# Feed-forward tiles regrouped 3-3-3-1, the normalized rows moved in the slab, and the routing table built down partitions and transposed into one row

A Trainium2 kernel in raw Bass, reviewed for correctness before it was run.

## The reference

~~~python
import numpy as np
import jax
import jax.numpy as jnp
def _softmax(x, axis=-1):
    return jax.nn.softmax(x, axis=axis)
def _gelu(x):
    return jax.nn.gelu(x, approximate=True)
def _silu(x):
    return jax.nn.silu(x)
def _sigmoid(x):
    return jax.nn.sigmoid(x)
def _layernorm(x, axis=-1, eps=1e-05):
    m = jnp.mean(x, axis=axis, keepdims=True)
    v = jnp.var(x, axis=axis, keepdims=True)
    return (x - m) / jnp.sqrt(v + eps)
def _scatter_add(tgt, idx, src, axis=0):
    return tgt.at[idx].add(src)
def _segment_sum(src, seg, n):
    return jax.ops.segment_sum(src, seg, n)
kernel_name = 'mk_gps_d1_gnn_r8_0d0820'
def setup_inputs(seed: int=0):
    np.random.seed(seed)
    _w = jnp.asarray
    def _rec_inputs():
        import jax
        import jax.numpy as jnp
        _gk = jax.random.key(seed)
        x = -8.776e-05 + 1 * jax.random.normal(jax.random.fold_in(_gk, 1), (1250, 512), jnp.float32)
        src = jax.random.randint(jax.random.fold_in(_gk, 2), (40000,), 0, 1250, jnp.int32)
        dst = jax.random.randint(jax.random.fold_in(_gk, 3), (40000,), 0, 1250, jnp.int32)
        _o = jnp.argsort(dst, stable=True)
        src = src[_o]
        dst = dst[_o]
        return (x, src, dst)
    x, src, dst = _rec_inputs()
    def _L0_gnn_setup():
        import jax, jax.numpy as jnp
        import numpy as np
        N_NODES = 1250
        N_EDGES = 20000
        D_IN = 512
        D_HID = 1024
        key = jax.random.key(seed)
        ks = jax.random.split(key, 8)
        feat = jax.random.normal(ks[0], (N_NODES, D_IN), dtype=jnp.float32)
        W1 = jax.random.normal(ks[1], (D_IN, D_HID), dtype=jnp.float32) * (1.0 / np.sqrt(D_IN))
        b1 = jnp.zeros((D_HID,), dtype=jnp.float32)
        W2 = jax.random.normal(ks[2], (D_HID, D_IN), dtype=jnp.float32) * (1.0 / np.sqrt(D_HID))
        b2 = jnp.zeros((D_IN,), dtype=jnp.float32)
        eps = jnp.zeros((1,), dtype=jnp.float32)
        src = jax.random.randint(ks[3], (N_EDGES,), 0, N_NODES, dtype=jnp.int32)
        dst = jax.random.randint(ks[4], (N_EDGES,), 0, N_NODES, dtype=jnp.int32)
        return {'feat': feat, 'W1': W1, 'b1': b1, 'W2': W2, 'b2': b2, 'eps': eps, 'src': src, 'dst': dst}
    _L0_gnn_all = _L0_gnn_setup()
    _L0_gnn_in = {k: v for k, v in _L0_gnn_all.items() if k in ('W1', 'b1', 'W2', 'b2', 'eps')}
    del _L0_gnn_all
    def _L0_mix_setup():
        import jax, jax.numpy as jnp
        import numpy as np
        HEADS = 8
        DIM_HEAD = 64
        SCALE = DIM_HEAD ** (-0.5)
        key = jax.random.key(seed)
        k1, k2, k3 = jax.random.split(key, 3)
        B, N, D = (2, 512, 512)
        x = jax.random.normal(k1, (B, N, D), dtype=jnp.float32)
        W_qkv = jax.random.normal(k2, (3 * HEADS * DIM_HEAD, D), dtype=jnp.float32) * D ** (-0.5)
        W_out = jax.random.normal(k3, (D, HEADS * DIM_HEAD), dtype=jnp.float32) * (HEADS * DIM_HEAD) ** (-0.5)
        b_out = jnp.zeros((D,), dtype=jnp.float32)
        return {'x': x, 'W_qkv': W_qkv, 'W_out': W_out, 'b_out': b_out}
    _L0_mix_all = _L0_mix_setup()
    _L0_mix_in = {k: v for k, v in _L0_mix_all.items() if k in ('W_qkv', 'W_out', 'b_out')}
    del _L0_mix_all
    def _L0_ffn_setup():
        import jax, jax.numpy as jnp
        import numpy as np
        from jax import lax
        N_EXPERTS = 16
        TOP_K = 2
        D_MODEL = 512
        D_FF = 256
        key = jax.random.key(seed)
        ks = jax.random.split(key, 7)
        s_in = 1.0 / np.sqrt(D_MODEL)
        s_ff = 1.0 / np.sqrt(D_FF)
        x = jax.random.normal(ks[0], (2, 256, D_MODEL), dtype=jnp.float32)
        router_w = jax.random.uniform(ks[1], (N_EXPERTS, D_MODEL), jnp.float32, -s_in, s_in)
        router_b = jax.random.uniform(ks[2], (N_EXPERTS,), jnp.float32, -s_in, s_in)
        w1 = jax.random.uniform(ks[3], (N_EXPERTS, D_FF, D_MODEL), jnp.float32, -s_in, s_in)
        b1 = jax.random.uniform(ks[4], (N_EXPERTS, D_FF), jnp.float32, -s_in, s_in)
        w2 = jax.random.uniform(ks[5], (N_EXPERTS, D_MODEL, D_FF), jnp.float32, -s_ff, s_ff)
        b2 = jax.random.uniform(ks[6], (N_EXPERTS, D_MODEL), jnp.float32, -s_ff, s_ff)
        return {'x': x, 'router_w': router_w, 'router_b': router_b, 'w1': w1, 'b1': b1, 'w2': w2, 'b2': b2}
    _L0_ffn_all = _L0_ffn_setup()
    _L0_ffn_in = {k: v for k, v in _L0_ffn_all.items() if k in ('router_w', 'router_b', 'w1', 'b1', 'w2', 'b2')}
    del _L0_ffn_all
    return {'x': x, 'src': src, 'dst': dst, 'L0_gnn_W1': _L0_gnn_in['W1'], 'L0_gnn_b1': _L0_gnn_in['b1'], 'L0_gnn_W2': _L0_gnn_in['W2'], 'L0_gnn_b2': _L0_gnn_in['b2'], 'L0_gnn_eps': _L0_gnn_in['eps'], 'L0_mix_W_qkv': _L0_mix_in['W_qkv'], 'L0_mix_W_out': _L0_mix_in['W_out'], 'L0_mix_b_out': _L0_mix_in['b_out'], 'L0_ffn_router_w': _L0_ffn_in['router_w'], 'L0_ffn_router_b': _L0_ffn_in['router_b'], 'L0_ffn_w1': _L0_ffn_in['w1'], 'L0_ffn_b1': _L0_ffn_in['b1'], 'L0_ffn_w2': _L0_ffn_in['w2'], 'L0_ffn_b2': _L0_ffn_in['b2']}
def reference(x, src, dst, L0_gnn_W1, L0_gnn_b1, L0_gnn_W2, L0_gnn_b2, L0_gnn_eps, L0_mix_W_qkv, L0_mix_W_out, L0_mix_b_out, L0_ffn_router_w, L0_ffn_router_b, L0_ffn_w1, L0_ffn_b1, L0_ffn_w2, L0_ffn_b2):
    import jax
    import jax.numpy as jnp
    def _L0_gnn_ref(feat, W1, b1, W2, b2, eps, src, dst):
        import jax, jax.numpy as jnp
        import numpy as np
        N_NODES = 1250
        N_EDGES = 20000
        D_IN = 512
        D_HID = 1024
        msgs = feat[src]
        neigh = jax.ops.segment_sum(msgs, dst, num_segments=feat.shape[0])
        rst = (1.0 + eps[0]) * feat + neigh
        h = jnp.maximum(rst @ W1 + b1, 0.0)
        h = h @ W2 + b2
        return h + feat
    def _L0_mix_ref(x, W_qkv, W_out, b_out):
        import jax, jax.numpy as jnp
        import numpy as np
        HEADS = 8
        DIM_HEAD = 64
        SCALE = DIM_HEAD ** (-0.5)
        B, N, D = x.shape
        qkv = jnp.einsum('bnd,ed->bne', x, W_qkv)
        q, k, v = jnp.split(qkv, 3, axis=-1)
        def to_heads(t):
            return t.reshape(B, N, HEADS, DIM_HEAD).transpose(0, 2, 1, 3)
        q, k, v = (to_heads(q), to_heads(k), to_heads(v))
        q = q * SCALE
        qk = jnp.einsum('bhnd,bhmd->bhnm', q, k)
        qk = jax.nn.relu(qk)
        attn = jnp.einsum('bhnm,bhmd->bhnd', qk, v)
        out = attn.transpose(0, 2, 1, 3).reshape(B, N, HEADS * DIM_HEAD)
        return jnp.einsum('bne,de->bnd', out, W_out) + b_out
    def _L0_ffn_ref(x, router_w, router_b, w1, b1, w2, b2):
        import jax, jax.numpy as jnp
        import numpy as np
        from jax import lax
        N_EXPERTS = 16
        TOP_K = 2
        D_MODEL = 512
        D_FF = 256
        B, S, D = x.shape
        xt = x.reshape(-1, D)
        logits = xt @ router_w.T + router_b
        probs = jax.nn.softmax(logits, axis=-1)
        topk_p, topk_i = lax.top_k(probs, TOP_K)
        onehot = jax.nn.one_hot(topk_i, N_EXPERTS, dtype=probs.dtype)
        gates = jnp.sum(onehot * topk_p[..., None], axis=1)
        def expert_step(acc, packed):
            w1e, b1e, w2e, b2e, ge = packed
            h = jax.nn.gelu(xt @ w1e.T + b1e, approximate=False)
            y = h @ w2e.T + b2e
            return (acc + y * ge[:, None], None)
        out, _ = lax.scan(expert_step, jnp.zeros_like(xt), (w1, b1, w2, b2, gates.T))
        return out.reshape(B, S, D)
    xn = _layernorm(x, axis=-1)
    x = x + _L0_gnn_ref(xn, L0_gnn_W1, L0_gnn_b1, L0_gnn_W2, L0_gnn_b2, L0_gnn_eps, src, dst) + _L0_mix_ref(xn[None], L0_mix_W_qkv, L0_mix_W_out, L0_mix_b_out)[0]
    x = x + _L0_ffn_ref(_layernorm(x, axis=-1)[None], L0_ffn_router_w, L0_ffn_router_b, L0_ffn_w1, L0_ffn_b1, L0_ffn_w2, L0_ffn_b2)[0]
    return x
_drawn_inputs = setup_inputs
def setup_inputs(seed=0):
    import zlib
    import numpy as np
    out = dict(_drawn_inputs(seed))
    spreads = {'L0_gnn_b1': (0.0, 2.0), 'L0_gnn_b2': (0.0, 2.0), 'L0_mix_b_out': (0.0, 2.0)}
    factors = {'L0_ffn_router_w': 8.0,
     'L0_ffn_router_b': 26.293,
     'L0_ffn_w1': 8.0,
     'L0_ffn_b1': 55.447,
     'L0_ffn_w2': 8.0,
     'L0_ffn_b2': 64.0}
    for name, (base, spread) in spreads.items():
        noise = np.random.default_rng([zlib.crc32(name.encode()), seed]).standard_normal(out[name].shape)
        drawn = base * np.exp(spread * noise) if base else spread * noise
        out[name] = jnp.asarray(drawn.astype(out[name].dtype))
    for name, factor in factors.items():
        out[name] = (out[name] * factor).astype(out[name].dtype)
    return out
~~~

## The kernel before

This version passed the check below.

Parts that the change does not touch are left out, as marked.

~~~python
from contextlib import ExitStack
import concourse.bass as bass
from concourse import mybir
P = 128
N = 1250
D = 512
NT = 10
LAST = N - (NT - 1) * P
KD = D // P
HEADS, DH = 8, 64
PAIRS = HEADS // 2
BLOCKS = [(0, 418), (418, 416), (834, 416)]
BW = 418
FC_TILES = [range(0, 3), range(3, 6), range(6, 8), range(8, 10)]
LN_GROUPS = NT // 2
NEEDS = [-(-(o + n) // P) for o, n in BLOCKS]
HID = 1024
KH = HID // P
EDGES = 40000
CE = 125
CP = 80
CJ = 4
NC = CP * CJ
WD = 16
NW = NT * P // WD
WPG = P // WD
WCOL = NT * WD
RING = 2
WBUF = 8
OHW = P + WCOL
RW = max(-(-EDGES * WD // (N * CE)) + 1, 1) * OHW
USUAL = [-(-EDGES * max(0, min(WD, N - w * WD)) // (N * CE)) + 1 for w in range(NW)]
FIRST = [sum(USUAL[:w]) for w in range(NW + 1)]
HALVES = [sorted({0, n // 2}) for n in USUAL]
BEFORE = [sum(len(h) for h in HALVES[:w]) for w in range(NW + 1)]
EXP = 16
DFF = 256
KF = DFF // P
EW = KD * DFF + KF * D
MAXT = 2 * N // P + EXP + 5
EPS = 1e-5
SCALE = DH ** -0.5
CAP = NT * P
XS_ROWS = EXP * CAP + 6 * P
FILLS = [range(i * (XS_ROWS // P) // HEADS * P, (i + 1) * (XS_ROWS // P) // HEADS * P) for i in range(HEADS)]
FAR_DOWN = -3.0e38
WHOLE = 12582912.0
FAR = 1000.0
def layer(nc, x, src, dst, wqkv, wo, bo, gw1, gb1, gw2, gb2, geps, rw, rb, ew, eb1, eb2, out):
    f32r = mybir.dt.float32r
    f32, f16, bf16, i32 = mybir.dt.float32, mybir.dt.float16, mybir.dt.bfloat16, mybir.dt.int32
    ALU = mybir.AluOpType
    ACT = mybir.ActivationFunctionType
    X = mybir.AxisListType.X
    xn_rows = nc.dram_tensor("xn_rows", [NT * P, D], f32, kind="Internal").ap()
    xs = nc.dram_tensor("slots", [XS_ROWS, D], f32, kind="Internal").ap()
    with ExitStack() as ctx:
        def sb(name, shape, dt=f32):
            return ctx.enter_context(nc.sbuf_tensor(name, shape, dt))
        def sem(name):
            return ctx.enter_context(nc.semaphore(name))
        SLAB = 198848
        SLAB_AT = -(-nc.sbuf_base // 32) * 32
        arena = sb("arena", [P, SLAB // 4])
        def at(a, shape, parts=P):
            n = 1
            for s in shape:
# ... lines 68 to 76 left out
        A_T, RINGB, VALB = 0, 10240, 24576
        XN, RSTT, SET0 = 27216, 47696, 68176
        SETB = 3 * 4 * N + 120
        TMPK = SET0 + SETB
        SET1 = 88416
        NPB = 2
        RSTB = RINGB + 7680
        SPAREB = RSTB + 4 * D
        QT, KT, VT = 117408, 137408, 157888
        XR = VT + 4 * NT * D
        K32, Q32, VAT = SET0, VT, SET1 + 8192
        PROBS = SET0 + 4 * PAIRS * N
# ... lines 89 to 100 left out
        NCP = NC + max(USUAL)
# ... lines 102 to 121 left out
        W1H = 12288
        w1_hi = [split_tensor(f"w1_hi{k}", W1H + 4 * HID * k if k < 3 else XN + 4 * D * 8, [HID]) for k in range(KD)]
        w1_lo = [split_tensor(f"w1_lo{k}", W1RAW + 4 * HID * k, [HID]) for k in range(KD)]
        rst_hi, rst_lo = ([split_tensor(f"{name}{k}", at_byte + 4 * NT * P * k, [NT * P]) for k in range(KD)]
                          for name, at_byte in (("rst_hi", KT), ("rst_lo", RSTT)))
        w1, w2 = at(W1RAW, [KD, HID]), at(W2RAW, [KH, D])
        w2_lo = split_tensor("w2_lo", W2RAW, [KH, D])
        w2_hi = split_tensor("w2_hi", VT, [KH, D])
        HB = 3 * P
        h_hi = split_tensor("h_hi", HHI, [KH, HB])
        h_lo = split_tensor("h_lo", HHI + 4 * KH * HB, [KH, HB])
        h_32 = at(HHI + 4 * KH * HB, [KH, HB])
        xr = at(VT + NT * D * 4, [NT, D])
        x2n_t = at(VT + NT * D * 4 - 4096, [2, KD, P])
        x2n = at(XN, [NT, D])
        E_BASE = 16384 // 4
        def expert_at(e):
            return E_BASE + (EXP - 1 - e) * EW
        S = 4 * (E_BASE + EXP * EW)
        xg = at(S, [2, D])
        xg_t = at(S + 4096, [2, KD, P])
        hg_t = at(S + 8192, [2, KF, P])
        y_sb = at(S + 10240, [2, D])
        yg = at(0, [2, NT, D])
        def small(k, *shape):
            return at(640 * k, list(shape))
        logits, prob, tmp, oh1, oh2, rank, gates = (small(k, NT, EXP) for k in range(7))
        red, red2, red3, top_e, sums_red, sums_red2 = (at(4480 + 40 * k, [NT]) for k in range(6))
        total, ntile, tstart, tend, skip = (at(4736 + 64 * k, [EXP]) for k in range(5))
        tef, tsum = at(5120, [MAXT]), at(5280, [MAXT])
        many = at(5440, [EXP, NT])
        cum = at(6080, [EXP, EXP])
        tcmp = at(7104, [MAXT, EXP])
        tskip = at(9664, [MAXT, EXP])
        gates_t = at(S + 14336, [NT * P], parts=EXP)
        w1_now = at(S + 19456, [2, KD * DFF])
        ident = sb("ident", [P, P])
        spare_col = sb("spare_col", [CE, 2, 1])
        spare_f = sb("spare_f", [CE, 4])
        spare_i = sb("spare_i", [CE, 1], i32)
        bias_b2, bias_bo = sb("bias_b2", [P, D]), sb("bias_bo", [P, D])
        iota16 = sb("iota16", [P, WCOL], f16)
        tri = sb("tri", [P, P], bf16)
# ... lines 165 to 169 left out
        first5 = sb("first5", [CP, CJ])
        last5 = sb("last5", [CP, CJ])
        mincol = sb("mincol", [NW, 2])
        minrow = sb("minrow", [1, 2 * NW])
        bounds = sb("bounds", [1, NW, 2], i32)
        extras = sb("extras", [1, NW // 2], i32)
        valid = sb("valid", [P, NT])
        einv = sb("einv", [P, EXP])
        thr = sb("thr", [P, NT])
        tidx = sb("tidx", [P, MAXT])
        below = sb("below", [P, EXP, EXP])
        eps_c = sb("eps_c", [P, 1])
        eps1 = sb("eps1", [P, 1])
        b1 = sb("b1", [P, KH])
        rw_sb = sb("rw_sb", [P, KD, EXP])
        rb_sb = sb("rb_sb", [P, EXP])
        b2_sb = sb("b2_sb", [EXP, D])
        eb1_sb = sb("eb1_sb", [P, EXP * KF])
        ebase = sb("ebase", [P, EXP])
        seen = sb("seen", [P, EXP], bf16)
        seen_f = sb("seen_f", [P, EXP])
        tbase = sb("tbase", [P, MAXT], i32)
        stats = sb("stats", [P, NT, 6])
        mv = sb("mv", [P, NT, 2])
        std = sb("std", [P, NT])
        rstd = sb("rstd", [P, NT])
        gate = sb("gate", [P, 2, NT])
        slot = sb("slot", [P, 2, NT], i32)
        te = sb("te", [P, MAXT], i32)
        lies_at = sb("lies_at", [P, MAXT], i32)
        npair = sb("npair", [P, 1], i32)
        bank = [ctx.enter_context(nc.psum_tensor(f"bank{i}", [P, 512], f32)) for i in range(8)]
        AV, AW, NB = 4, (5, 7), 6
        def window_at(w):
            return bank[AW[w // 2 % 2]][:, w % 2 * WCOL:w % 2 * WCOL + WCOL]
        x_in = [sem(f"x_in{i}") for i in range(LN_GROUPS)]
        edges_in, bias_in, b1_in, rw_in, rb_in, b2_in, eps_in = (
            sem(s) for s in ("edges_in", "bias_in", "b1_in", "rw_in", "rb_in", "b2_in", "eps_in"))
        wk_in, wq_in, wv_in, w1_in, w2_in, wo_in, eb1_in = (sem(s) for s in ("wk_in", "wq_in", "wv_in", "w1_in", "w2_in", "wo_in", "eb1_in"))
        ew_in = [sem(f"ew_in{e}") for e in range(EXP)]
# ... lines 210 to 228 left out
            sem(s) for s in ("qk_ps", "p0_ready", "p1_ready", "av_step", "av_saved"))
        v_saved = sem("v_saved")
        q_split, k_split = sem("q_split"), sem("k_split")
        out_ps, out_added = sem("out_ps"), sem("out_added")
        w2_hi_ready, w2_lo_ready = sem("w2_hi_ready"), sem("w2_lo_ready")
        wo_hi_ready, wo_lo_ready, o_hi_ready = (sem(n) for n in ("wo_hi_ready", "wo_lo_ready", "o_hi_ready"))
        w1_hi_ready, w1_lo_ready, rst_hi_ready, rst_lo_ready = (
            sem(n) for n in ("w1_hi_ready", "w1_lo_ready", "rst_hi_ready", "rst_lo_ready"))
        hid_ps, hid_hi, hid_lo = sem("hid_ps"), sem("hid_hi"), sem("hid_lo")
        mix_ps, x2_ready = sem("mix_ps"), sem("x2_ready")
        var2_ready, std2_ready, x2n_ready, x2nt_ps, x2nt_saved, logit_ps = (
            sem(s) for s in ("var2_ready", "std2_ready", "x2n_ready", "x2nt_ps", "x2nt_saved", "logit_ps"))
        shifted_ready, exp_ready, mask_ready, rank_ps, slots_ready, route_ready = (
            sem(s) for s in ("shifted_ready", "exp_ready", "mask_ready", "rank_ps", "slots_ready", "route_ready"))
        gates_ready, gt_ps, gt_saved, gb_ps, gb_added = (
            sem(s) for s in ("gates_ready", "gt_ps", "gt_saved", "gb_ps", "gb_added"))
        scattered, w_ready = sem("scattered"), sem("w_ready")
        xg_in = [sem(f"xg_in{i}") for i in range(2)]
        xgt_ps = [sem(f"xgt_ps{i}") for i in range(2)]
# ... lines 248 to 256 left out
        def rows(t):
            return LAST if t == NT - 1 else P
        projections = ([(which, 0, b) for b in range(len(BLOCKS)) for which in ("k", "q")]
                       + [(which, p, b) for p in range(1, PAIRS) for which in ("k", "q") for b in range(len(BLOCKS))])
        turned_before = [[t for t in range(NEEDS[b - 1] if b else 0, NEEDS[b])] if (which, p) == ("k", 0) else []
                         for which, p, b in projections]
        NPROJ = len(projections)
        steps = [(p, b, t) for p in range(PAIRS) for b in range(len(BLOCKS)) for t in range(NT)]
        NS = len(steps)
        NM = PAIRS * len(BLOCKS)
        NPRE = NPROJ + NT
        HIGH_FROM = 8
        PREP, FROM, EARLY = 4, 8, 16
        EVERY = 1.675
# ... lines 271 to 297 left out
        def _(sp):
            xv = x[0:(NT - 1) * P, :].rearrange("(t p) d -> p t d", p=P)
            def tiles_of_x(i, landed):
                sp.dma_start(xr[:, 2 * i:min(2 * i + 2, NT - 1), :],
                             xv[:, 2 * i:min(2 * i + 2, NT - 1), :]).then_inc(landed, 16)
            def columns_of_w(i, landed):
                sp.dma_start(w_qkv[:, (i + 1) % 3, :, :], wqkv[:, :, i * D:(i + 1) * D]).then_inc(landed, 16)
# ... lines 305 to 319 left out
            for i, fill in enumerate(FILLS):
                sp.wait_ge(qk_ps, 1 + i * NS // len(FILLS))
                sp.dma_start(xs[fill.start:fill.stop, :].rearrange("(t p) d -> p t d", p=P),
                             zeros.unsqueeze(1).to_broadcast([P, len(fill) // P, D])).then_inc(zero_filled, 16)
                if i == 5:
                    sp.dma_start(w_o[:, :, :], wo).then_inc(wo_in, 16)
            def expert(e):
                sp.dma_start(arena[:, expert_at(e):expert_at(e) + EW], ew[e]).then_inc(ew_in[e], 16)
            def rows_of(i):
                return xs[bass.ds(sp.value_load(tbase[0:1, bass.ds(i, 1)], min_val=0, max_val=XS_ROWS - P), P), :]
# ... lines 330 to 338 left out
            sp.dma_start(w2[:, :, :], gw2).then_inc(w2_in, 16)
            sp.wait_ge(hid_ps, KH * len(FC_TILES))
            for e in (0, 9, 10, 11, EXP - 1):
                expert(e)
# ... lines 343 to 364 left out
        def _(pool):
# ... lines 366 to 387 left out
            link(pool.memset(tri[:, :], 1.0))
            link(pool.affine_select(out=tri[:, :], in_=tri[:, :], compare_op=ALU.is_ge, fill=0.0,
                                    base=-1, pattern=[[1, P]], channel_multiplier=-1))
            link(pool.memset(valid[:, :], 1.0))
            link(pool.affine_select(out=valid[:, NT - 1:NT], in_=valid[:, NT - 1:NT], compare_op=ALU.is_ge,
                                    fill=0.0, base=LAST - 1, pattern=[[0, 1]], channel_multiplier=-1))
            link(pool.memset(below[:, :, :], 1.0))
            link(pool.affine_select(out=below[:, :, :], in_=below[:, :, :], compare_op=ALU.is_ge, fill=0.0,
                                    base=-1, pattern=[[1, EXP], [-1, EXP]], channel_multiplier=0))
            link(pool.memset(ones[:, :], 1.0))
            def ramp(t, pattern, base=0, per_partition=0):
                link(pool.iota(t, pattern=pattern, base=base, channel_multiplier=per_partition,
                               allow_small_or_imprecise_dtypes=True))
            ramp(iota16[:, :], [[1, WCOL]])
            ramp(win_idx[:, :], [[1, NW]])
            ramp(chunk_idx[:, :], [[1, CJ]], 0, CJ)
            ramp(chunk_neg[:, :], [[-1, CJ]], 0, -CJ)
            ramp(einv[:, :], [[-1, EXP]], EXP)
            ramp(thr[:, :], [[P, NT]])
            ramp(tidx[:, :], [[1, MAXT]])
            ramp(ebase[:, :], [[CAP, EXP]])
            pool.sem_inc(consts_ready, 1)
            pool.wait_ge(bias_in, 32)
            link(pool.tensor_tensor(bias_b2[:, :], bias_b2[:, :], bias_bo[:, :], ALU.add))
            pool.sem_inc(bias_ready, 1)
            pool.wait_ge(edge_ps, 1)
            link(pool.memset(zeros, 0.0))
            pool.sem_inc(zeros_ready, 1)
            def split_pair(p):
                pool.wait_ge(proj_saved, 6 * (p + 1))
                for hi, lo, of, ready in ((k_hi, k_lo, k_t, k_split), (q_hi, q_lo, q_t, q_split)):
                    link(pool.tensor_copy(hi[p][:, :], of[:, p, :]))
                    link(pool.tensor_tensor(lo[p][:, :], of[:, p, :], hi[p][:, :].bitcast(f32), ALU.subtract))
                    pool.sem_inc(ready, 1)
            def window_columns(w):
                if w == 0:
# ... lines 424 to 435 left out
            def link_spare(ins):
                ins.then_inc(spare_chain, 1)
                pool.reg_add(links, links, 1)
                pool.wait_ge(spare_chain, pool.snap(links, min_val=1, max_val=16 * NW * NC))
                pool.sem_inc(spare_waited, 1)
            def spare_chunks(w):
                both = pool.value_load(extras[0:1, w // 2:w // 2 + 1], min_val=0, max_val=2 * NC)
# ... lines 443 to 446 left out
            def spare_window(w):
                extra = pool.value_load(bounds[0:1, w, 1:2], min_val=0, max_val=NC)
                with pool.If(extra > 0):
# ... lines 450 to 452 left out
                    with pool.Fori(0, extra):
                        pool.wait_ge(spare_used, pool.snap(pairs, min_val=0, max_val=NW * NC) + 1)
                        pool.sem_inc(spare_waited, 1)
                        link_spare(pool.tensor_copy(
                            spare_col[:, :, :], edge_cols[:, :, bass.ds(pool.snap(chunk, min_val=0, max_val=NC - 1), 1)]))
# ... lines 458 to 469 left out
                        pool.indirect_dma_start(
                            out=spare_rows, out_offset=None, in_=xn_rows,
                            in_offset=bass.IndirectOffsetOnAxis(ap=spare_i[:, :], axis=0)).then_inc(spare_in, 16)
                        pool.tensor_scalar(spare_to, iota16[0:CE, 0:P], to, None, ALU.is_equal).then_inc(spare_ready, 1)
                        pool.reg_add(pairs, pairs, 1)
                        pool.reg_add(chunk, chunk, 1)
                    pool.wait_ge(spare_ready, pool.snap(pairs, min_val=1, max_val=NW * NC))
                    pool.sem_inc(spare_waited, 1)
            for _, what, i in sorted([(start(max(w - 4, 0)), "cols", w) for w in range(NW)]
                                     + [(6 * (p + 1) + 0.5, "split", p) for p in range(PAIRS)]
# ... lines 480 to 484 left out
            for t in (8, 9) + tuple(range(8)):
                r = rows(t)
                pool.wait_ge(base_in[t // 2], 48 if t // 2 == LN_GROUPS - 1 else 32)
                pool.tensor_tensor(xr[0:r, t, :], xr[0:r, t, :], xn[0:r, t, :], ALU.add).then_inc(base_ready, 1)
            pool.wait_ge(zero_filled, 16 * HEADS)
            for t in range(NT):
                pool.wait_ge(slots_ready, 1 + sum(1 for tiles in FC_TILES if tiles[-1] < t))
                for k in range(2):
                    pool.indirect_dma_start(
                        out=xs, out_offset=bass.IndirectOffsetOnAxis(ap=slot[0:rows(t), k, t:t + 1], axis=0),
                        in_=x2n[0:rows(t), t, :], in_offset=None).then_inc(scattered, 16)
            pool.wait_ge(xg_in[1], 16)
            pool.wait_ge(mix_ps, NT)
            late = [3, 4, 5, 6, 7, 8, 12, 13, 14]
            def load_next():
                e = late.pop(0)
                pool.dma_start(arena[:, expert_at(e):expert_at(e) + EW], ew[e]).then_inc(ew_in[e], 16)
            load_next()
            load_next()
# ... lines 504 to 521 left out
        def _(act):
# ... lines 523 to 603 left out
            def exponents(f):
                tt = slice(FC_TILES[f][0], FC_TILES[f][-1] + 1)
                act.wait_ge(shifted_ready, f + 1)
                act.activation(prob[:, tt, :], logits[:, tt, :], ACT.Exp).then_inc(exp_ready, 1)
# ... lines 608 to 611 left out
            for f, tiles in enumerate(FC_TILES):
                n = min(N, tiles[-1] * P + P) - tiles[0] * P
                if tiles[0]:
                    act.wait_ge(mix_ps, tiles[0])
                for m in range(KH):
                    if tiles[0] == 0:
                        act.activation(w2_hi[:, m, :], w2[:, m, :], copy).then_inc(w2_hi_ready, 1)
                    act.wait_ge(hid_ps, g + 1)
                    act.activation(h_32[:, m, 0:n], bank[g % 4][:, 0:n], ACT.Relu, bias=b1[:, m:m + 1])
                    act.activation(h_hi[:, m, 0:n], bank[g % 4][:, 0:n], ACT.Relu,
                                   bias=b1[:, m:m + 1]).then_inc(hid_hi, 1)
                    g += 1
                    if tiles[0] and m == 5:
                        exponents(f - 1)
                for t in tiles:
                    act.wait_ge(var2_ready, t + 1)
                    act.activation(std[:, t:t + 1], std[:, t:t + 1], ACT.Sqrt).then_inc(std2_ready, 1)
                    act.wait_ge(x2nt_ps, t + 1)
                    if t >= 2:
                        act.wait_ge(logit_ps, t - 1)
                    act.activation(x2n_t[:, t % 2, :, :], bank[6][:, :].rearrange("p (k n) -> p k n", k=KD),
                                   copy).then_inc(x2nt_saved, 1)
            act.wait_ge(mix_ps, NT)
            for e in range(1, 3):
                act.dma_start(arena[:, expert_at(e):expert_at(e) + EW], ew[e]).then_inc(ew_in[e], 16)
            exponents(len(FC_TILES) - 1)
            for tiles in FC_TILES[:-1]:
                for t in tiles:
                    act.wait_ge(gt_ps, t + 1)
# ... lines 641 to 664 left out
        def _(dve):
# ... lines 666 to 670 left out
            def spread(i):
                dve.wait_ge(x_in[i], 32 if i == LN_GROUPS - 1 else 16)
                if i == LN_GROUPS - 1:
                    dve.wait_ge(xpad_ready, 1)
# ... lines 675 to 682 left out
            for i in range(LN_GROUPS):
# ... lines 684 to 687 left out
                for t in (2 * i, 2 * i + 1):
                    dve.tensor_scalar(xn[:, t, :], xr[:, t, :], mv[:, t, 0:1], rstd[:, t:t + 1],
                                      ALU.subtract, ALU.mult).then_inc(xn_ready, 1)
            dve.wait_ge(edges_in, 32)
            dve.wait_ge(consts_ready, 2)
# ... lines 693 to 702 left out
            dve.scalar_tensor_tensor(out=val_f, in0=val_f, scalar=float(WD), in1=off_i,
                                     op0=ALU.mult, op1=ALU.add).then_inc(edge_ready, 1)
            for jj in range(CJ):
                dve.tensor_scalar(marks[:, 0, :, jj], win_idx[:, :], last5[:, jj:jj + 1], FAR, ALU.is_gt, ALU.mult)
# ... lines 707 to 713 left out
            link(last)
            dve.tensor_reduce(marks2, marks.rearrange("p a w j -> p (a w) j"), X, ALU.min).then_inc(marks_ready, 1)
            dve.wait_ge(mins_ps, 1)
            dve.tensor_reduce(mincol[:, :], bank[AW[0]][0:NW, 0:2 * CP].rearrange("w (a p) -> w a p", a=2), X,
                              ALU.min).then_inc(mincol_ready, 1)
            dve.wait_ge(min_ps, 1)
            link(dve.tensor_copy(minrow[:, :], bank[NB][0:1, 0:2 * NW]))
# ... lines 721 to 746 left out
            def do(what, i, half=0):
                if what == "window":
# ... lines 749 to 752 left out
                    if i >= RING:
                        dve.wait_ge(onehots_used, FIRST[i - RING] + min(k0 + n, USUAL[i - RING]))
                    hot = ring[:, i % RING * RW + k0 * OHW:i % RING * RW + (k0 + n) * OHW].rearrange(
                        "p (k c) -> p k c", c=OHW)
# ... lines 757 to 763 left out
                else:
# ... lines 765 to 769 left out
                    dve.scalar_tensor_tensor(out=rst, in0=xn_lo[i][:, :].bitcast(f32), scalar=eps1[:, 0:1],
                                             in1=rst, op0=ALU.mult, op1=ALU.add).then_inc(rst_ready, 1)
            for turn in range(FROM, NPRE):
                if HIGH_FROM < turn <= HIGH_FROM + NT:
# ... lines 774 to 808 left out
            def add_out(t):
                r = rows(t)
                dve.wait_ge(base_ready, min(t + 3, NT))
                dve.wait_ge(bias_ready, 1)
                link(dve.tensor_tensor(xr[0:r, t, :], xr[0:r, t, :], bias_b2[0:r, :], ALU.add))
# ... lines 814 to 870 left out
            def tally(f):
# ... lines 872 to 875 left out
                link(dve.tensor_copy(seen[:, :], seen_f[:, :]))
            def weigh(f):
                tiles = FC_TILES[f]
                n, tt = len(tiles), slice(tiles[0], tiles[-1] + 1)
                pr = prob[:, tt, :]
                dve.wait_ge(exp_ready, f + 1)
                link(dve.tensor_reduce(red2[:, tt], pr, X, ALU.add))
                link(dve.reciprocal(red3[:, tt], red2[:, tt]))
                link(dve.tensor_tensor(pr, pr, over_e(red3[:, tt], n), ALU.mult))
                dve.tensor_reduce(gate[:, 0, tt], pr, X, ALU.max)
                link(dve.tensor_tensor(tmp[:, tt, :], pr, oh2[:, tt, :], ALU.mult))
                dve.tensor_reduce(gate[:, 1, tt], tmp[:, tt, :], X, ALU.add)
                mask_v = mask16[:, tiles[0] * EXP:(tiles[-1] + 1) * EXP].rearrange("p (t e) -> p t e", e=EXP)
                link(dve.tensor_tensor(gates[:, tt, :], pr, mask_v, ALU.mult))
                dve.sem_inc(gates_ready, 1)
            dve.wait_ge(out_added, NT)
            g = 0
            for f, tiles in enumerate(FC_TILES):
                n = min(N, tiles[-1] * P + P) - tiles[0] * P
                for m in range(KH):
                    if tiles[0] == 0:
                        dve.wait_ge(w2_hi_ready, m + 1)
                        dve.scalar_tensor_tensor(out=w2_lo[:, m, :], in0=w2[:, m, :], scalar=1.0, in1=w2_hi[:, m, :].bitcast(f32),
                                                 op0=ALU.mult, op1=ALU.subtract).then_inc(w2_lo_ready, 1)
                    dve.wait_ge(hid_hi, g + 1)
                    dve.tensor_tensor(h_lo[:, m, 0:n], h_32[:, m, 0:n], h_hi[:, m, 0:n].bitcast(f32),
                                      ALU.subtract).then_inc(hid_lo, 1)
                    g += 1
                    if f and m == 4:
                        pick(f - 1)
                    if f and m == 7:
                        place(f - 1)
                        tally(f - 1)
                        weigh(f - 1)
                for t in tiles:
                    r = rows(t)
                    dve.wait_ge(mix_ps, t + 1)
                    link(dve.tensor_tensor(xr[0:r, t, :], xr[0:r, t, :], bank[4 + t % 2][0:r, :], ALU.add))
                    dve.sem_inc(x2_ready, 1)
                    link(dve.bn_stats(stats[:, t, :], xr[:, t, :]))
                    link(dve.bn_aggr(mv[:, t, :], stats[:, t, :]))
                    dve.tensor_scalar_add(std[:, t:t + 1], mv[:, t, 1:2], EPS).then_inc(var2_ready, 1)
                    dve.wait_ge(std2_ready, t + 1)
                    link(dve.reciprocal(rstd[:, t:t + 1], std[:, t:t + 1]))
                    dve.tensor_scalar(x2n[:, t, :], xr[:, t, :], mv[:, t, 0:1], rstd[:, t:t + 1],
                                      ALU.subtract, ALU.mult).then_inc(x2n_ready, 1)
            pick(len(FC_TILES) - 1)
            place(len(FC_TILES) - 1)
            link(dve.tensor_copy(total, bank[7][:, 2 * NT * EXP:2 * NT * EXP + EXP]))
            link(dve.tensor_tensor(many, total.unsqueeze(2).to_broadcast([P, EXP, NT]),
                                   thr[:, :].unsqueeze(1).to_broadcast([P, EXP, NT]), ALU.is_gt))
            link(dve.tensor_reduce(ntile, many, X, ALU.add))
            dve.tensor_scalar(skip, ntile, float(-P), float(CAP), ALU.mult, ALU.add)
            link(dve.tensor_tensor(cum, ntile.unsqueeze(1).to_broadcast([P, EXP, EXP]), below[:, :, :], ALU.mult))
            link(dve.tensor_reduce(tstart, cum, X, ALU.add))
            link(dve.tensor_tensor(tend, tstart, ntile, ALU.add))
            dve.tensor_scalar(red2[:, 0:1], tend[:, EXP - 1:EXP], 1.0, None, ALU.add)
            link(dve.tensor_tensor(tcmp, tidx[:, :].unsqueeze(2).to_broadcast([P, MAXT, EXP]),
                                   tend.unsqueeze(1).to_broadcast([P, MAXT, EXP]), ALU.is_ge))
            dve.tensor_reduce(tef, tcmp, X, ALU.add)
            dve.tensor_copy(npair[:, :], red2[:, 0:1])
            link(dve.tensor_tensor(tskip, tcmp, skip.unsqueeze(1).to_broadcast([P, MAXT, EXP]), ALU.mult))
            dve.tensor_scalar(te[:, :], tef, float(EXP - 1), None, ALU.min)
            dve.tensor_single_scalar(npair[:, :], npair[:, :], 1, op=ALU.arith_shift_right)
            link(dve.tensor_reduce(tsum, tskip, X, ALU.add))
            dve.tensor_scalar(lies_at[:, :], te[:, :], float(-EW), float(expert_at(0)), ALU.mult, ALU.add)
            link(dve.scalar_tensor_tensor(out=tbase[:, :], in0=tidx[:, :], scalar=float(P), in1=tsum,
                                          op0=ALU.mult, op1=ALU.add))
            dve.sem_inc(route_ready, 1)
            weigh(len(FC_TILES) - 1)
            for a in range(2):
                dve.sem_inc(y_saved[a], 1)
                dve.sem_inc(y_stored[a], 16)
            def take_w1(a, i):
                e = dve.value_load(te[0:1, bass.ds(i, 1)], min_val=0, max_val=EXP - 1)
                lies = dve.value_load(lies_at[0:1, bass.ds(i, 1)], min_val=expert_at(EXP - 1), max_val=expert_at(0))
                dve.wait_ge(w_ready, e + 1)
                dve.tensor_copy(w1_now[:, a, :], arena[:, bass.ds(lies, KD * DFF)]).then_inc(w1_ready[a], 1)
            for a in range(2):
                take_w1(a, a)
            n = dve.value_load(npair[0:1, 0:1], min_val=1, max_val=(MAXT - 3) // 2)
            with dve.Fori(0, n) as j:
                for a in range(2):
# ... lines 959 to 964 left out
            for t in range(NT):
# ... lines 966 to 972 left out
                dve.scalar_tensor_tensor(out=xr[0:r, t, :], in0=yg[0:r, 1, t, :], scalar=gate[0:r, 1, t:t + 1],
                                         in1=xr[0:r, t, :], op0=ALU.mult, op1=ALU.add).then_inc(res_ready, 1)
        @block.tensor
        def _(pe):
# ... lines 977 to 1127 left out
            for t in range(NT):
                r = rows(t)
                pe.wait_ge(av_saved, NM - len(BLOCKS) + sum(1 for o, n in BLOCKS if o < t * P + r))
                if t >= 8:
                    pe.wait_ge(out_added, t - 7)
                for p in range(PAIRS):
                    for i, (o, w) in enumerate(((o_hi, w_o_hi), (o_hi, w_o_lo), (o_lo, w_o_hi))):
                        ins = pe.matmul(bank[(5 + t) % 8][0:r, :], o[p][:, t * P:t * P + r], w[p][:, :],
                                        start=(p == 0 and i == 0), stop=(p == PAIRS - 1 and i == 2))
                ins.then_inc(out_ps, 1)
            def mix(t, first, hidden):
                r = rows(t)
                c = (t - first) * P
                if t >= 2:
                    pe.wait_ge(x2_ready, t - 1)
                for m in range(KH):
                    if t == first:
                        pe.wait_ge(hid_lo, hidden + m + 1)
                    for i, (h, w) in enumerate(((h_hi, w2_hi[:, m, :]), (h_lo, w2_hi[:, m, :]), (h_hi, w2_lo[:, m, :]))):
                        ins = pe.matmul(bank[4 + t % 2][0:r, :], h[:, m, c:c + r], w,
                                        start=(m == 0 and i == 0), stop=(m == KH - 1 and i == 2))
                ins.then_inc(mix_ps, 1)
            def turn_x2n(t):
                pe.wait_ge(x2n_ready, t + 1)
                if t:
                    pe.wait_ge(x2nt_saved, t)
                for k in range(KD):
                    ins = pe.transpose(bank[6][:, k * P:(k + 1) * P], x2n[:, t, k * P:(k + 1) * P], ident[:, :])
                ins.then_inc(x2nt_ps, 1)
            def route(t):
                pe.wait_ge(x2nt_saved, t + 1)
                f = sum(1 for tiles in FC_TILES if tiles[-1] < t)
                if f and t == FC_TILES[f][0]:
                    pe.wait_ge(slots_ready, f)
                for k in range(KD):
                    ins = pe.matmul(bank[7][:, t * EXP:(t + 1) * EXP], x2n_t[:, t % 2, k, :], rw_sb[:, k, :],
                                    start=(k == 0), stop=(k == KD - 1))
                ins.then_inc(logit_ps, 1)
            def ranks(f):
                def ahead(to, of, mask, start, stop):
                    return pe.matmul(bank[7][:, to * EXP:(to + 1) * EXP], of[:, :], mask, start=start, stop=stop,
# ... lines 1169 to 1185 left out
            for f, tiles in enumerate(FC_TILES):
                o = tiles[0] * P
                n = min(N, tiles[-1] * P + P) - o
                for m in range(KH):
                    if g < 4:
                        pe.wait_ge(out_added, 4 + g)
                    else:
                        pe.wait_ge(hid_hi, g - 3)
                    if g == 0 or g == KH // 2:
                        pe.wait_ge(w1_lo_ready, KD if g == 0 else 2 * KD)
                    for k in range(KD):
                        for i, (w, r) in enumerate(((w1_hi, rst_hi), (w1_hi, rst_lo), (w1_lo, rst_hi))):
                            ins = pe.matmul(bank[g % 4][:, 0:n], w[k][:, m * P:(m + 1) * P], r[k][:, o:o + n],
                                            start=(k == 0 and i == 0), stop=(k == KD - 1 and i == 2))
                    ins.then_inc(hid_ps, 1)
                    g += 1
                    if o and m == 1:
                        turn_x2n(tiles[0] - 1)
                        route(tiles[0] - 2)
                    if o and m == 3:
                        route(tiles[0] - 1)
                    if o and m == 6:
                        ranks(f - 1)
                pe.wait_ge(w2_lo_ready, KH)
                pe.wait_ge(out_added, NT)
                for t in tiles:
                    mix(t, tiles[0], g - KH)
                    if t - 1 in tiles:
                        turn_x2n(t - 1)
                    if t - 2 in tiles:
                        route(t - 2)
            route(NT - 2)
            turn_x2n(NT - 1)
            route(NT - 1)
            ranks(len(FC_TILES) - 1)
            def turn_rows(a):
                for k in range(KD):
                    ins = pe.transpose(bank[4 + a][:, k * P:(k + 1) * P], xg[:, a, k * P:(k + 1) * P], ident[:, :])
                ins.then_inc(xgt_ps[a], 1)
            def turn_gates(f):
                pe.wait_ge(gates_ready, f + 1)
                for t in FC_TILES[f]:
                    if t >= 2:
                        pe.wait_ge(gt_saved, t - 1)
                    pe.transpose(bank[t % 2][0:EXP, 0:P], gates[:, t, :], ident[:, :]).then_inc(gt_ps, 1)
            for f in range(len(FC_TILES) - 1):
                turn_gates(f)
            pe.wait_ge(x2_ready, NT)
            for a in range(2):
                pe.wait_ge(xg_in[a], 16)
                turn_rows(a)
            turn_gates(len(FC_TILES) - 1)
            pe.wait_ge(gt_saved, NT)
            pe.wait_ge(route_ready, 1)
            n = pe.value_load(npair[0:1, 0:1], min_val=1, max_val=(MAXT - 3) // 2)
            with pe.Fori(0, n) as j:
                e = [pe.value_load(te[0:1, bass.ds(2 * j + a, 1)], min_val=0, max_val=EXP - 1) for a in range(2)]
                lies = [pe.value_load(lies_at[0:1, bass.ds(2 * j + a, 1)], min_val=expert_at(EXP - 1),
                                      max_val=expert_at(0)) for a in range(2)]
# ... lines 1245 to 1273 left out
def kernel(x, src, dst, L0_gnn_W1, L0_gnn_b1, L0_gnn_W2, L0_gnn_b2, L0_gnn_eps, L0_mix_W_qkv, L0_mix_W_out,
# ... lines 1275 to 1293 left out
    args = [nc.dram_tensor(k, a.shape, mybir.dt.from_np(a.dtype), kind="ExternalInput").ap() for k, a in arrays.items()]
    out = nc.dram_tensor("out", (N, D), mybir.dt.float32, kind="ExternalOutput").ap()
# ... lines 1296 to 1299 left out
~~~

## The change

The last feed-forward group shrinks to the single tile 9. Less work then stands between the final hidden matmuls and the expert loop, and the ranks of tiles 6 to 8 overlap with `mix(9)`. `x2n` moves down to `VALB` so that tile 8's normalized rows can be written while `w1_hi[3]` is still needed. The per-tile routing values are computed with one routing tile per partition, on [40,16] operands instead of [128,40,16]. Three PE transposes then turn them into a one-row int32 table for register loads, and `weigh` for the third group is deferred until after the table.

~~~diff
--- before.py
+++ after.py
@@ -10,9 +10,9 @@
 HEADS, DH = 8, 64
 PAIRS = HEADS // 2
 BLOCKS = [(0, 418), (418, 416), (834, 416)]
 BW = 418
-FC_TILES = [range(0, 3), range(3, 6), range(6, 8), range(8, 10)]
+FC_TILES = [range(0, 3), range(3, 6), range(6, 9), range(9, 10)]
 LN_GROUPS = NT // 2
 NEEDS = [-(-(o + n) // P) for o, n in BLOCKS]
 HID = 1024
 KH = HID // P
@@ -132,9 +132,9 @@
         h_lo = split_tensor("h_lo", HHI + 4 * KH * HB, [KH, HB])
         h_32 = at(HHI + 4 * KH * HB, [KH, HB])
         xr = at(VT + NT * D * 4, [NT, D])
         x2n_t = at(VT + NT * D * 4 - 4096, [2, KD, P])
-        x2n = at(XN, [NT, D])
+        x2n = at(VALB, [NT, D])
         E_BASE = 16384 // 4
         def expert_at(e):
             return E_BASE + (EXP - 1 - e) * EW
         S = 4 * (E_BASE + EXP * EW)
@@ -147,13 +147,14 @@
             return at(640 * k, list(shape))
         logits, prob, tmp, oh1, oh2, rank, gates = (small(k, NT, EXP) for k in range(7))
         red, red2, red3, top_e, sums_red, sums_red2 = (at(4480 + 40 * k, [NT]) for k in range(6))
         total, ntile, tstart, tend, skip = (at(4736 + 64 * k, [EXP]) for k in range(5))
-        tef, tsum = at(5120, [MAXT]), at(5280, [MAXT])
+        tef, tsum = at(5120, [1], parts=MAXT), at(5280, [1], parts=MAXT)
+        cols = at(5360, [3], parts=MAXT)
         many = at(5440, [EXP, NT])
         cum = at(6080, [EXP, EXP])
-        tcmp = at(7104, [MAXT, EXP])
-        tskip = at(9664, [MAXT, EXP])
+        tcmp = at(7104, [EXP], parts=MAXT)
+        tskip = at(9664, [EXP], parts=MAXT)
         gates_t = at(S + 14336, [NT * P], parts=EXP)
         w1_now = at(S + 19456, [2, KD * DFF])
         ident = sb("ident", [P, P])
         spare_col = sb("spare_col", [CE, 2, 1])
@@ -175,9 +176,9 @@
         extras = sb("extras", [1, NW // 2], i32)
         valid = sb("valid", [P, NT])
         einv = sb("einv", [P, EXP])
         thr = sb("thr", [P, NT])
-        tidx = sb("tidx", [P, MAXT])
+        tidx = sb("tidx", [MAXT, 1])
         below = sb("below", [P, EXP, EXP])
         eps_c = sb("eps_c", [P, 1])
         eps1 = sb("eps1", [P, 1])
         b1 = sb("b1", [P, KH])
@@ -187,18 +188,17 @@
         eb1_sb = sb("eb1_sb", [P, EXP * KF])
         ebase = sb("ebase", [P, EXP])
         seen = sb("seen", [P, EXP], bf16)
         seen_f = sb("seen_f", [P, EXP])
-        tbase = sb("tbase", [P, MAXT], i32)
+        table = sb("table", [1, 3, MAXT], i32)
+        te, lies_at, tbase = (table[:, c, :] for c in range(3))
         stats = sb("stats", [P, NT, 6])
         mv = sb("mv", [P, NT, 2])
         std = sb("std", [P, NT])
         rstd = sb("rstd", [P, NT])
         gate = sb("gate", [P, 2, NT])
         slot = sb("slot", [P, 2, NT], i32)
-        te = sb("te", [P, MAXT], i32)
-        lies_at = sb("lies_at", [P, MAXT], i32)
-        npair = sb("npair", [P, 1], i32)
+        npair = sb("npair", [1, 1], i32)
         bank = [ctx.enter_context(nc.psum_tensor(f"bank{i}", [P, 512], f32)) for i in range(8)]
         AV, AW, NB = 4, (5, 7), 6
         def window_at(w):
             return bank[AW[w // 2 % 2]][:, w % 2 * WCOL:w % 2 * WCOL + WCOL]
@@ -234,9 +234,9 @@
         wo_hi_ready, wo_lo_ready, o_hi_ready = (sem(n) for n in ("wo_hi_ready", "wo_lo_ready", "o_hi_ready"))
         w1_hi_ready, w1_lo_ready, rst_hi_ready, rst_lo_ready = (
             sem(n) for n in ("w1_hi_ready", "w1_lo_ready", "rst_hi_ready", "rst_lo_ready"))
         hid_ps, hid_hi, hid_lo = sem("hid_ps"), sem("hid_hi"), sem("hid_lo")
-        mix_ps, x2_ready = sem("mix_ps"), sem("x2_ready")
+        mix_ps, x2_ready, table_ready, table_ps = (sem(n) for n in ("mix_ps", "x2_ready", "table_ready", "table_ps"))
         var2_ready, std2_ready, x2n_ready, x2nt_ps, x2nt_saved, logit_ps = (
             sem(s) for s in ("var2_ready", "std2_ready", "x2n_ready", "x2nt_ps", "x2nt_saved", "logit_ps"))
         shifted_ready, exp_ready, mask_ready, rank_ps, slots_ready, route_ready = (
             sem(s) for s in ("shifted_ready", "exp_ready", "mask_ready", "rank_ps", "slots_ready", "route_ready"))
@@ -403,9 +403,9 @@
             ramp(chunk_idx[:, :], [[1, CJ]], 0, CJ)
             ramp(chunk_neg[:, :], [[-1, CJ]], 0, -CJ)
             ramp(einv[:, :], [[-1, EXP]], EXP)
             ramp(thr[:, :], [[P, NT]])
-            ramp(tidx[:, :], [[1, MAXT]])
+            ramp(tidx[:, :], [[0, 1]], 0, 1)
             ramp(ebase[:, :], [[CAP, EXP]])
             pool.sem_inc(consts_ready, 1)
             pool.wait_ge(bias_in, 32)
             link(pool.tensor_tensor(bias_b2[:, :], bias_b2[:, :], bias_bo[:, :], ALU.add))
@@ -620,9 +620,9 @@
                     act.activation(h_32[:, m, 0:n], bank[g % 4][:, 0:n], ACT.Relu, bias=b1[:, m:m + 1])
                     act.activation(h_hi[:, m, 0:n], bank[g % 4][:, 0:n], ACT.Relu,
                                    bias=b1[:, m:m + 1]).then_inc(hid_hi, 1)
                     g += 1
-                    if tiles[0] and m == 5:
+                    if tiles[0] and m == (KH - 1 if f == len(FC_TILES) - 1 else 5):
                         exponents(f - 1)
                 for t in tiles:
                     act.wait_ge(var2_ready, t + 1)
                     act.activation(std[:, t:t + 1], std[:, t:t + 1], ACT.Sqrt).then_inc(std2_ready, 1)
@@ -900,14 +900,16 @@
                     dve.wait_ge(hid_hi, g + 1)
                     dve.tensor_tensor(h_lo[:, m, 0:n], h_32[:, m, 0:n], h_hi[:, m, 0:n].bitcast(f32),
                                       ALU.subtract).then_inc(hid_lo, 1)
                     g += 1
-                    if f and m == 4:
+                    short = f == len(FC_TILES) - 1
+                    if f and m == (KH - 1 if short else 4):
                         pick(f - 1)
-                    if f and m == 7:
+                    if f and m == KH - 1:
                         place(f - 1)
                         tally(f - 1)
-                        weigh(f - 1)
+                        if not short:
+                            weigh(f - 1)
                 for t in tiles:
                     r = rows(t)
                     dve.wait_ge(mix_ps, t + 1)
                     link(dve.tensor_tensor(xr[0:r, t, :], xr[0:r, t, :], bank[4 + t % 2][0:r, :], ALU.add))
@@ -929,20 +931,23 @@
             link(dve.tensor_tensor(cum, ntile.unsqueeze(1).to_broadcast([P, EXP, EXP]), below[:, :, :], ALU.mult))
             link(dve.tensor_reduce(tstart, cum, X, ALU.add))
             link(dve.tensor_tensor(tend, tstart, ntile, ALU.add))
             dve.tensor_scalar(red2[:, 0:1], tend[:, EXP - 1:EXP], 1.0, None, ALU.add)
-            link(dve.tensor_tensor(tcmp, tidx[:, :].unsqueeze(2).to_broadcast([P, MAXT, EXP]),
-                                   tend.unsqueeze(1).to_broadcast([P, MAXT, EXP]), ALU.is_ge))
-            dve.tensor_reduce(tef, tcmp, X, ALU.add)
-            dve.tensor_copy(npair[:, :], red2[:, 0:1])
-            link(dve.tensor_tensor(tskip, tcmp, skip.unsqueeze(1).to_broadcast([P, MAXT, EXP]), ALU.mult))
-            dve.tensor_scalar(te[:, :], tef, float(EXP - 1), None, ALU.min)
-            dve.tensor_single_scalar(npair[:, :], npair[:, :], 1, op=ALU.arith_shift_right)
+            link(dve.tensor_scalar(tcmp, tend[0:MAXT, :], tidx[:, :], None, ALU.is_le))
+            link(dve.tensor_reduce(tef, tcmp, X, ALU.add))
+            link(dve.tensor_tensor(tskip, tcmp, skip[0:MAXT, :], ALU.mult))
+            dve.tensor_scalar(cols[:, 0:1], tef, float(EXP - 1), None, ALU.min)
             link(dve.tensor_reduce(tsum, tskip, X, ALU.add))
-            dve.tensor_scalar(lies_at[:, :], te[:, :], float(-EW), float(expert_at(0)), ALU.mult, ALU.add)
-            link(dve.scalar_tensor_tensor(out=tbase[:, :], in0=tidx[:, :], scalar=float(P), in1=tsum,
+            dve.tensor_scalar(cols[:, 1:2], cols[:, 0:1], float(-EW), float(expert_at(0)), ALU.mult, ALU.add)
+            link(dve.scalar_tensor_tensor(out=cols[:, 2:3], in0=tidx[:, :], scalar=float(P), in1=tsum,
                                           op0=ALU.mult, op1=ALU.add))
+            dve.sem_inc(table_ready, 1)
+            link(dve.tensor_copy(npair[:, :], red2[0:1, 0:1]))
+            link(dve.tensor_single_scalar(npair[:, :], npair[:, :], 1, op=ALU.arith_shift_right))
+            dve.wait_ge(table_ps, 1)
+            link(dve.tensor_copy(table[:, :, :], bank[2][0:1, 0:3 * MAXT].rearrange("p (c n) -> p c n", c=3)))
             dve.sem_inc(route_ready, 1)
+            weigh(len(FC_TILES) - 2)
             weigh(len(FC_TILES) - 1)
             for a in range(2):
                 dve.sem_inc(y_saved[a], 1)
                 dve.sem_inc(y_stored[a], 16)
@@ -1140,8 +1145,10 @@
                 c = (t - first) * P
                 if t >= 2:
                     pe.wait_ge(x2_ready, t - 1)
                 for m in range(KH):
+                    if t == NT - 1 and m == 5:
+                        ranks(len(FC_TILES) - 2)
                     if t == first:
                         pe.wait_ge(hid_lo, hidden + m + 1)
                     for i, (h, w) in enumerate(((h_hi, w2_hi[:, m, :]), (h_lo, w2_hi[:, m, :]), (h_hi, w2_lo[:, m, :]))):
                         ins = pe.matmul(bank[4 + t % 2][0:r, :], h[:, m, c:c + r], w,
@@ -1198,14 +1205,15 @@
                             ins = pe.matmul(bank[g % 4][:, 0:n], w[k][:, m * P:(m + 1) * P], r[k][:, o:o + n],
                                             start=(k == 0 and i == 0), stop=(k == KD - 1 and i == 2))
                     ins.then_inc(hid_ps, 1)
                     g += 1
-                    if o and m == 1:
+                    short = f == len(FC_TILES) - 1
+                    if o and m == (3 if short else 1):
                         turn_x2n(tiles[0] - 1)
                         route(tiles[0] - 2)
-                    if o and m == 3:
+                    if o and m == (6 if short else 3):
                         route(tiles[0] - 1)
-                    if o and m == 6:
+                    if o and m == 6 and not short:
                         ranks(f - 1)
                 pe.wait_ge(w2_lo_ready, KH)
                 pe.wait_ge(out_added, NT)
                 for t in tiles:
@@ -1213,12 +1221,15 @@
                     if t - 1 in tiles:
                         turn_x2n(t - 1)
                     if t - 2 in tiles:
                         route(t - 2)
-            route(NT - 2)
             turn_x2n(NT - 1)
             route(NT - 1)
             ranks(len(FC_TILES) - 1)
+            pe.wait_ge(table_ready, 1)
+            for c in range(3):
+                ins = pe.transpose(bank[2][0:1, c * MAXT:(c + 1) * MAXT], cols[:, c:c + 1], ident[0:MAXT, 0:MAXT])
+            ins.then_inc(table_ps, 1)
             def turn_rows(a):
                 for k in range(KD):
                     ins = pe.transpose(bank[4 + a][:, k * P:(k + 1) * P], xg[:, a, k * P:(k + 1) * P], ident[:, :])
                 ins.then_inc(xgt_ps[a], 1)
~~~

## The check

The check is the build for the chip, then a run in the instruction-level simulator with its race detector on. The run must end, and the outputs must be finite and agree with the reference within bounds. The ways it can end:

A. it passes
B. a data race: two accesses to the same memory (SBUF, PSUM or DRAM) that nothing orders, a PSUM bank conflict among them
C. a semaphore race: a wait that different increments can meet, or an increment or clear that is not ordered with a wait and can change what the wait sees
D. deadlock or hang: instructions wait on each other for ever, whether the build finds the cycle, the simulator stops, or the run times out
E. NaN or inf turns up in an output or on the way
F. wrong values: finite, but they differ from the reference by more than the check allows
G. a read of memory that was never written or still holds another tile's data, or an access out of bounds
H. the build refuses the kernel: no space, an operand or instruction that the hardware rules do not allow, or a check of the builder such as low-precision accumulation
I. the chip stops the program with an error

## The review, before the run

**Slab addresses.** `x2n` now spans 24576 to 45056, and `w1_hi[0..2]` end at exactly 24576. `w1_hi[3]` occupies `XN + 4 * D * 8` = 43600 to 47696.
- Tile 8 is now written before the hidden matmuls of group 3 have all run. It lies at 40960 to 43008, clear of `w1_hi[3]`; at the old address it would have overwritten it.
- Tile 9 (43008 to 45056) overlaps `w1_hi[3]`, but it is written after `mix_ps` reaches 10, so after every hidden matmul.
- Expert 15 ends at 24576. Experts 12, 13 and 14 overlap `x2n` as before. Pool loads them after `xg_in[1]`, and that gather should follow the scatters.

**Least trusted place.** The newly used bytes are 24576 to 27216. Their earlier owner is in lines left out.
- Edge columns or `val_f` there would be safe. Their readers precede the aggregation, and `add_out` waits for `base_ready` up to 10.
- If `zeros` lay there, SP's fill DMAs would read it while DVE writes `x2n[:, 0, :]`. The only visible wait on `zero_filled` is on Pool. Nothing shown places `zeros` there, and 22528 to 24576 would hold it too.

**PE order, group 3.** Hidden matmuls g=24 to 27 need `hid_hi` 21 to 24, all from group 2.
- ACT is then blocked on `x2nt_ps` 9, which `turn_x2n(8)` at m=3 supplies. m=3 is the last place that works, because g=28 needs `hid_hi` 25.
- `route(7)` needs `x2nt_saved` 8, and `route(8)` at m=6 needs 9. Both arrive.
- Turns and routes 0 to 9 are each issued once. The dropped `route(NT - 2)` is now the m=6 call.

**Ranks inside `mix(9)`.** PE needs `hid_lo` 25 to 29, then `mask_ready` 3 from `pick(2)`. DVE runs `pick(2)` after `hid_lo` 32, and it needs `logit_ps` 9, already given. `place(2)` needs `rank_ps` 3, which PE supplies before it resumes m=5. ACT's `exponents(2)` comes after `hid_hi` 32. There is no cycle. The open accumulation is in bank 5 and the ranks write bank 7, so the zero regions are separate.

**Bank 7.** `route(9)` satisfies `t == FC_TILES[f][0]` with f=3 and waits for `slots_ready` 3, after `place(2)` has read the ranks. `ranks(3)` waits for `mask_ready` 4.

**Bank 2.** The last ACT read of it (g=30) is ordered by `hid_hi`, DVE, `table_ready`, PE. DVE reads after `table_ps`, and PE reuses the bank only after `route_ready`.

**Table arithmetic.** `tend <= tidx` equals the old `tidx >= tend`.
- `cols[:, 0:1]` is complete before `cols[:, 1:2]` reads it, because the linked `tsum` reduction stands between them. The last link covers columns 1 and 2 before `table_ready`.
- `expert_at(0)` is 34816 and rows stay below 21248, so the values are exact in fp32.
- Three blocks of 40 fit in 120 columns. The existing one-row `minrow` read from PSUM is a precedent for a [1, n] result.
- `cols` at 5360 to 5372 lies between `tsum` and `many` at 5440. `tidx` is ready behind `consts_ready`.

**Late `weigh(2)`.** It touches tiles 6 to 8 only. `red2[:, 0:1]` is overwritten for the table, but tile 0 was weighed earlier. `gates_ready` still rises in group order, and `turn_gates(2)` comes after PE has supplied `table_ps`.

**Shapes.** Group 2 has n=384 = `HB`; group 3 has n=98 = `LAST`. `mix(9)` reads columns 0 to 98. One-tile reductions are [P,1,16] and valid. The table takes 480 bytes, as the three old arrays did, and all register loads already used partition 0.

Chances: A 74%, B 12%, C 1%, D 4%, E 1%, F 3%, G 2%, H 3%, I 0%.

Forecast: A

## The result

The version passed the check. It also gave the right result on a Trainium2 chip.

## An earlier try

An earlier version of this change failed with a data race:

~~~text
RaceCondition: Single-core race (core 0)
WRITE(arena) without proper synchronization with prior op READ(w1_hi3_97) which is PE instruction #2572, but this WRITE is only synchronized with PE instructions through #2557.
Prior Instruction I-22534 :  PE Matmult out=[dt.float32@bank0_set:[[512, 128], [1, 98]]] in=[dt.float32r@rst_lo3_109_set+1152:[[1280, 128], [1, 98]], dt.float32r@w1_hi3_97_set:[[1024, 128], [1, 128]]] start_tensor_calc=False stop_tensor_calc=False tile_size=(128, 128) tile_position=(0, 0) 
Current Instruction I-15634 : DVE TensorScalarPtr wait:S[dve_chain]>=134 out=[dt.float32@arena_set+10900:[[49712, 128], [1, 512]]] in=[dt.float32@arena_set+48688:[[49712, 128], [1, 512]], dt.float32@mv_set+16:[[20, 128], [1, 1]], dt.float32@rstd_set+8:[[10, 128], [1, 1]]] op0=AluOpType.subtract reverse0=False op1=AluOpType.mult reverse1=False apply_transpose=False is_tensor_scalar_addr=False is_scalar_tensor_tensor=False is_tensor_tensor_scan=False negate_second_output=False  update:S[x2n_ready]++1
~~~

From that version to this one:

~~~diff
--- before.py
+++ after.py
@@ -127,19 +127,19 @@
         w1, w2 = at(W1RAW, [KD, HID]), at(W2RAW, [KH, D])
         w2_lo = split_tensor("w2_lo", W2RAW, [KH, D])
         w2_hi = split_tensor("w2_hi", VT, [KH, D])
         HB = 3 * P
         h_hi = split_tensor("h_hi", HHI, [KH, HB])
         h_lo = split_tensor("h_lo", HHI + 4 * KH * HB, [KH, HB])
         h_32 = at(HHI + 4 * KH * HB, [KH, HB])
         xr = at(VT + NT * D * 4, [NT, D])
         x2n_t = at(VT + NT * D * 4 - 4096, [2, KD, P])
-        x2n = at(XN, [NT, D])
+        x2n = at(VALB, [NT, D])
         E_BASE = 16384 // 4
         def expert_at(e):
             return E_BASE + (EXP - 1 - e) * EW
         S = 4 * (E_BASE + EXP * EW)
         xg = at(S, [2, D])
         xg_t = at(S + 4096, [2, KD, P])
         hg_t = at(S + 8192, [2, KF, P])
         y_sb = at(S + 10240, [2, D])
         yg = at(0, [2, NT, D])
@@ -935,19 +935,19 @@
             link(dve.tensor_scalar(tcmp, tend[0:MAXT, :], tidx[:, :], None, ALU.is_le))
             link(dve.tensor_reduce(tef, tcmp, X, ALU.add))
             link(dve.tensor_tensor(tskip, tcmp, skip[0:MAXT, :], ALU.mult))
             dve.tensor_scalar(cols[:, 0:1], tef, float(EXP - 1), None, ALU.min)
             link(dve.tensor_reduce(tsum, tskip, X, ALU.add))
             dve.tensor_scalar(cols[:, 1:2], cols[:, 0:1], float(-EW), float(expert_at(0)), ALU.mult, ALU.add)
             link(dve.scalar_tensor_tensor(out=cols[:, 2:3], in0=tidx[:, :], scalar=float(P), in1=tsum,
                                           op0=ALU.mult, op1=ALU.add))
             dve.sem_inc(table_ready, 1)
-            dve.tensor_copy(npair[:, :], red2[0:1, 0:1])
+            link(dve.tensor_copy(npair[:, :], red2[0:1, 0:1]))
             link(dve.tensor_single_scalar(npair[:, :], npair[:, :], 1, op=ALU.arith_shift_right))
             dve.wait_ge(table_ps, 1)
             link(dve.tensor_copy(table[:, :, :], bank[2][0:1, 0:3 * MAXT].rearrange("p (c n) -> p c n", c=3)))
             dve.sem_inc(route_ready, 1)
             weigh(len(FC_TILES) - 2)
             weigh(len(FC_TILES) - 1)
             for a in range(2):
                 dve.sem_inc(y_saved[a], 1)
                 dve.sem_inc(y_stored[a], 16)
~~~

## Which parts matter

Each of these was run through the same check:

- the change without its part at lines 933 to 1144 (from `link(dve.tensor_tensor(tcmp, tidx[:, :].unsqueeze(2).to_broadcast([P, `) of the kernel before: was refused by the build ("ValueError: Cannot broadcast partition dimension for SBTensorHandle or PSumTensorHandle /   line 1302, in kernel: layer(nc, *args, out) /   line 664, in layer: @block.vector")
- the change without its part at lines 1202 to 1221 (from `if o and m == 1:`) of the kernel before: deadlocked ("DeadlockException: Deadlock detected! / simulate(): machine quiescent with 47 timeline(s) still parked — deadlock: /   core 0 I-13012: parked on SemWait { wait: SyncWait { sync_type: semaphore, id: 216, ant_name: Some("slots_ready"), wait_mode: sem_ge_imm, wait_value: Some(3), wait_reg: None }, receive_overhead_ns: 8 }")

## Why

**Address of `x2n`: the earlier try decides this one.** In the kernel before, tiles 8 and 9 formed the last group, so both were normalized after all the hidden matmuls. In the 3-3-3-1 grouping, tile 8 is normalized before group 3's hidden matmuls have all run.

With `x2n = at(XN, [NT, D])`, tile 8 starts at 27216 + 8 × 2048 = 43600. `w1_hi[3]` starts at that same byte.

The tool named this pair. The DVE write at arena element 10900 is byte 43600, and `mv` offset 16 and `rstd` offset 8 mean tile 8. The PE read of `w1_hi3` writes `bank0` with `rst_lo` from column 1152, 98 wide: group 3, m=0, k=3.

The instruction numbers agree. Suppose #2557 is the last transpose of `turn_x2n(7)`. ACT's copy of it precedes the `Sqrt` that DVE waits for through `std2_ready`. `route(6)` then takes four matmuls, and #2572 is the eleventh matmul of m=0.

With `at(VALB, [NT, D])`, tile 8 covers 40960 to 43008 and ends below 43600. `w1_hi[0..2]` end at 24576, where `x2n` begins. Tile 9 (43008 to 45056) still overlaps `w1_hi[3]`, but `dve.wait_ge(mix_ps, t + 1)` makes it wait for 10, which follows every hidden matmul on PE.

**PE order in the one-tile group: the run without lines 1202 to 1221.** That run puts `ranks(2)` back at m=6 of group 3 and drops the table transposes.
- On PE, `ranks(2)` at m=6 stands before the matmuls of m=7.
- On DVE, the wait for `hid_hi` 32 stands before `pick(2)`, now at `KH - 1`.

So PE waits for `pick(2)`'s mask, DVE for `hid_hi` 32 from ACT, and ACT for `hid_ps` 32 from PE. The wait inside `ranks` is in lines left out. The parked `slots_ready` 3 fits, because it means that `place(2)` never finished (that `place` raises it is in lines left out). The missing `table_ps` alone would have stopped DVE only after `place(3)`.

In the version kept, `ranks(2)` runs inside `mix(9)` at m=5, after all the hidden matmuls have been issued. `mix(9)` accumulates in bank 5 and the ranks use bank 7, so no `first_mm` of one clears the other's bits.

`turn_x2n(8)` at m=3 is early enough: g=28 waits for `hid_hi` 25, and before that ACT waits for `x2nt_ps` 9. At m=4 the two would block each other (not run). ACT's `exponents(2)` had to move to `KH - 1` as well: at m=5 it would hold back `hid_hi` 31 and 32 while `pick(2)` stands behind 32 (not run; that `pick` raises `shifted_ready` is in lines left out).

**Table.** DVE raises `table_ready` after the linked write of `cols[:, 2:3]`. PE waits, transposes and raises `table_ps`, and DVE copies bank 2 and raises `route_ready`. `weigh(2)` comes after `table_ps` on DVE, and `turn_gates(2)` after the transposes on PE. With the transposes behind `turn_gates(2)`, each would wait for the other (not run).

The run without lines 933 to 1144 was refused because `tidx` now has 40 partitions and the old code broadcasts it to 128. It shows only that declaration and use belong together.

**`npair`.** The earlier try also lacked `link` on the copy, with the in-place shift directly behind it. The Trainium skill, "VectorE: DVE Perf Modes", says that same-engine order does not make such a read safe. That omission alone was not run.

**Not settled.** The earlier owner of bytes 24576 to 27216 is in lines left out; the pass shows that no race was found there, not who owned them.

## On a chip

The chip run gave the right result, so for this version correctness is not left to the simulator alone. One right run does not prove that every same-engine read on DVE is ordered: the Trainium skill, "VectorE: DVE Perf Modes", measured stale reads without a semaphore, and here the ordering rests on the `link` calls and semaphore waits in the code. Whether the regrouping saves time is not shown.

## The review in hindsight

The forecast was right. The step that decided it was placing `x2n` and `w1_hi[3]` in bytes and asking when each tile is written: "It lies at 40960 to 43008, clear of `w1_hi[3]`; at the old address it would have overwritten it." The earlier try failed on exactly that overlap. The check of tile 9, which still overlaps but waits for `mix_ps` 10, closed the rest of it.

The PE order was also worked out with counts. "m=3 is the last place that works, because g=28 needs `hid_hi` 25" is correct, and the walk through `ranks` inside `mix(9)` followed the waits that the deadlocked run closes into a cycle.

One real gap: the review never looked at the `npair` pair. `link(dve.tensor_copy(npair[:, :], red2[0:1, 0:1]))` is followed at once by an in-place shift of the same word. In the kernel before, a linked instruction stood between the two. The `link` now written on the copy is what orders them, and the earlier try lacked it. The place the review trusted least was the unseen owner of 24576 to 27216; the run found no race there.

## What to carry to other kernels

When tiles are regrouped, work out again when each tile is written, and compare its bytes with every operand that later groups still read: an overlay that was safe because a tile came last loses its ordering when the tile moves to an earlier group. When one engine's step is moved inside a loop, check the matching steps of the other engines too: a wait at m=6 for something another engine does only after it has the waiting engine's m=7 result is a cycle. When the linked instruction between a write and its in-place update on VectorE is removed, and no other wait stands there, put a semaphore wait or an explicit drain between the two: the wait orders them, not the instructions in between.
